# Quantized and plain causal attention blocks, each followed by top-two experts

A Trainium2 kernel in Tile, and a series of changes to it. Each change is traced through the code, then its result is given.

The kernel takes two batches of 512 tokens through an attention block with quantized weights, a top-two LoRA expert layer, a second attention block and the expert layer again. The second attention works on 32 pairs of heads: in iteration `n` of the main loop `maxima` finds the row maxima of pair `n`, `maxima_in` puts those of pair `n - 1` into the query buffer, and `probabilities` handles pair `n - 2`. `weighted_b` takes a finished group of two pairs one iteration after its last probabilities, and `fill` advances a generator called `side` that carries projections, output and expert work between these steps. Queries rotate through five `qs` buffers and keys through two `ks` buffers, all allocated once and overwritten in place. Semaphore waits come from the order in which the code accesses each tile, and inside the loop PE is scheduled by hand.

## The inputs

The reference program's inputs, by name, type and shape:

~~~text
L0_attn_a_hidden_states: float32 [2, 512, 512]
L0_attn_a_q_codes: int32 [512, 4096]
L0_attn_a_q_scales: float32 [4, 4096]
L0_attn_a_k_codes: int32 [512, 1024]
L0_attn_a_k_scales: float32 [4, 1024]
L0_attn_a_v_codes: int32 [512, 1024]
L0_attn_a_v_scales: float32 [4, 1024]
L0_attn_a_o_codes: int32 [4096, 512]
L0_attn_a_o_scales: float32 [32, 512]
L0_attn_b_Wq: float32 [512, 512]
L0_attn_b_Wk: float32 [512, 128]
L0_attn_b_Wv: float32 [512, 128]
L0_attn_b_Wo: float32 [512, 512]
L0_ffn_gate_w: float32 [8, 512]
L0_ffn_lora_A: float32 [8, 64, 512]
L0_ffn_lora_B: float32 [8, 512, 64]
~~~

## The kernel

This version passes the check below.

~~~python
from contextlib import ExitStack
import numpy as np
import concourse.bass as bass
import concourse.tile as tile
from concourse import mybir
from concourse.bass import ts
from concourse.masks import make_causal_mask, make_identity
from concourse._compat import with_exitstack
F32 = mybir.dt.float32
I32 = mybir.dt.int32
F32R = mybir.dt.float32r
AF = mybir.ActivationFunctionType
ALU = mybir.AluOpType
AX = mybir.AxisListType
PSUM = bass.MemoryType.PSUM
P = 128
B, S, DM = 2, 512, 512
NT = S // P
NC = DM // P
A_NH, A_NKV, A_HD = 32, 8, 128
A_G = A_NH // A_NKV
U = 512
B_NH, B_NKV, B_HD = 32, 8, 16
B_G = B_NH // B_NKV
STRIP = 32
NE, RANK = 8, 64
EPS = 1e-5
MASK = -1e30
@with_exitstack
def kernel_body(
    ctx: ExitStack,
    tc: tile.TileContext,
    x_in: bass.AP,
    q_codes: bass.AP,
    q_scales: bass.AP,
    k_codes: bass.AP,
    k_scales: bass.AP,
    v_codes: bass.AP,
    v_scales: bass.AP,
    o_codes: bass.AP,
    o_scales: bass.AP,
    wq_b: bass.AP,
    wkv_b: bass.AP,
    wo_b: bass.AP,
    gate_w: bass.AP,
    lora_a: bass.AP,
    lora_b: bass.AP,
    rope_a: bass.AP,
    rope_b: bass.AP,
    out: bass.AP,
):
    nc = tc.nc
    const = ctx.enter_context(tc.tile_pool(name="const", bufs=1))
    big = ctx.enter_context(tc.tile_pool(name="big", bufs=2))
    small = ctx.enter_context(tc.tile_pool(name="small", bufs=4))
    x = {}
    def load_x(which, b, pool, tag):
        xb = pool.tile([P, NT, DM], F32, tag=tag, name=f"x_{which}_{b}")
        for t in range(NT):
            nc.sync.dma_start(xb[:, t, :], x_in[b, ts(t, P), :])
            x[b, t] = xb[:, t, :]
    ident = const.tile([P, P], F32, tag="ident", name="ident")
    make_identity(nc, ident)
    mask = const.tile([P, P], F32, tag="mask", name="mask")
    make_causal_mask(nc, mask, MASK)
    tri = const.tile([P, S], F32, tag="tri", name="tri")
    nc.gpsimd.memset(tri[:, : S - P], 0.0)
    nc.gpsimd.tensor_copy(tri[:, S - P :], mask)
    eps = const.tile([P, 1], F32, tag="eps", name="eps")
    nc.gpsimd.memset(eps, EPS)
    root = const.tile([P, 1], F32, tag="root", name="root")
    nc.scalar.activation(root, eps, AF.Sqrt)
    order = const.tile([P, NE], F32, tag="order", name="order")
    for e in range(NE):
        nc.gpsimd.memset(order[:, e : e + 1], float(NE - e))
    def norm_transposed(b, which, pool, tag, take=None):
        var = small.tile([P, NT, 2], F32, tag="mv", name=f"mv_{which}_{b}")
        for t in range(NT):
            st = small.tile([P, 6], F32, tag="st", name=f"st_{which}_{b}_{t}")
            nc.vector.bn_stats(st, x[b, t])
            nc.vector.bn_aggr(var[:, t, :], st)
        std = small.tile([P, NT], F32, tag="std", name=f"std_{which}_{b}")
        nc.scalar.activation(std, var[:, :, 1], AF.Sqrt, bias=eps)
        rstd = small.tile([P, NT], F32, tag="rstd", name=f"rstd_{which}_{b}")
        nc.vector.reciprocal(rstd, std)
        xT = None if take else xtp.tile([P, NC, S], F32, tag="xnT", name=f"xnT_{which}_{b}")
        for t in range(NT):
            xn = x[b, t] if take else lnp.tile([P, DM], F32, tag="xn", name=f"xn_{which}_{b}_{t}")
            nc.vector.tensor_scalar(
                xn, x[b, t], var[:, t, 0:1], rstd[:, t : t + 1], ALU.subtract, ALU.mult
            )
            pt = pool.tile([P, NC, P], F32, tag=tag, name=f"pxT_{which}_{b}_{t}")
            for c in range(NC):
                nc.tensor.transpose(pt[:, c, :], xn[:, ts(c, P)], ident)
            if take:
                take(t, pt)
            else:
                nc.scalar.copy(xT[:, :, ts(t, P)], pt)
        return xT
    homes, banks, lora = {}, [], {}
    def place(kind, shape, name):
        if kind == "bank":
            pool, tag = banks[0]
            banks.append(banks.pop(0))
        else:
            pool, tag = homes[kind]
        return pool.tile(shape, F32, tag=tag, name=name)
    gw = const.tile([P, NC, STRIP], F32, tag="gw", name="gw")
    nc.gpsimd.memset(gw, 0.0)
    fold = const.tile([P, NE], F32, tag="fold", name="fold")
    nc.vector.tensor_reduce(
        fold, ident.rearrange("p (c e) -> p e c", e=STRIP)[:, :NE, :], AX.X, ALU.add
    )
    gate = ctx.enter_context(tc.tile_pool(name="gate", bufs=1))
    def load_lora(pool, tags):
        for k, src in (("a", lora_a), ("b", lora_b)):
            if k in tags:
                lora[k] = pool.tile([P, NC, DM], F32, tag=tags[k], name=f"lora_{k}")
                nc.sync.dma_start(lora[k], src.rearrange("(c p) n -> p c n", p=P))
    def halves(src, hi, lo):
        nc.scalar.copy(hi, src)
        nc.vector.tensor_tensor(lo, src, hi.bitcast(F32), ALU.subtract)
    MM = 0.9
    def norm_parts(b, which):
        var = small.tile([P, NT, 2], F32, tag="mv", name=f"mv_{which}_{b}")
        for t in range(NT):
            st = small.tile([P, 6], F32, tag="st", name=f"st_{which}_{b}_{t}")
            nc.vector.bn_stats(st, x[b, t])
            nc.vector.bn_aggr(var[:, t, :], st)
        std = small.tile([P, NT], F32, tag="std", name=f"std_{which}_{b}")
        nc.scalar.activation(std, var[:, :, 1], AF.Sqrt, bias=eps)
        rstd = small.tile([P, NT], F32, tag="rstd", name=f"rstd_{which}_{b}")
        nc.vector.reciprocal(rstd, std)
        yield 7.0
        xT = place("xT", [P, NC, S], f"xnT_{which}_{b}")
        for t in range(NT):
            xn = place("xn", [P, DM], f"xn_{which}_{b}_{t}")
            nc.vector.tensor_scalar(
                xn, x[b, t], var[:, t, 0:1], rstd[:, t : t + 1], ALU.subtract, ALU.mult
            )
            pt = place("bank", [P, NC, P], f"pxT_{which}_{b}_{t}")
            for c in range(NC):
                nc.tensor.transpose(pt[:, c, :], xn[:, ts(c, P)], ident)
            nc.scalar.copy(xT[:, :, ts(t, P)], pt)
            yield MM
        return xT
    def experts(b, which, store):
        xT = yield from norm_parts(b, which)
        nm = f"{which}_{b}"
        def st(tag, n=1):
            return gate.tile([P, NT, n], F32, tag=tag, name=f"{tag}_{nm}")
        def each(a):
            return a.to_broadcast([P, NT, NE])
        pg = place("bank", [P, S], f"pg_{nm}")
        for c in range(NC):
            nc.tensor.matmul(pg[ts(c, STRIP)], gw[:, c, :], xT[:, c, :], start=True, stop=True)
        shares = place("xn", [P, S], f"shares_{nm}")
        nc.scalar.copy(shares, pg)
        yield MM
        hT = place("hT", [P, NC, S], f"hT_{nm}")
        def ranks(er):
            ph = place("bank", [P, S], f"ph_{nm}_{er}")
            for c in range(NC):
                nc.tensor.matmul(
                    ph, lora["a"][:, c, ts(er, P)], xT[:, c, :], start=(c == 0), stop=(c == NC - 1)
                )
                if c == NC - 1:
                    nc.scalar.copy(hT[:, er, :], ph)
                yield MM
        yield from ranks(0)
        lg = place("bank", [P, NT, NE], f"lg_{nm}")
        for t in range(NT):
            nc.tensor.matmul(lg[:, t, :], shares[:, ts(t, P)], fold, start=True, stop=True)
        mx, pr, den, rden = st("gmx"), st("gp", NE), st("gden"), st("grden")
        nc.vector.tensor_reduce(mx, lg, AX.X, ALU.max)
        nc.vector.tensor_tensor(pr, lg, each(mx), ALU.subtract)
        nc.scalar.activation(pr, pr, AF.Exp)
        nc.vector.tensor_reduce(den, pr, AX.X, ALU.add)
        nc.vector.reciprocal(rden, den)
        nc.vector.tensor_tensor(pr, pr, each(rden), ALU.mult)
        yield MM
        best, hot = [], []
        left = pr
        for n in range(2):
            m, key, km, oh = st(f"m{n}"), st(f"key{n}", NE), st(f"km{n}"), st(f"oh{n}", NE)
            nc.vector.tensor_reduce(m, left, AX.X, ALU.max)
            nc.vector.tensor_tensor(key, left, each(m), ALU.is_equal)
            nc.vector.tensor_tensor(
                key, key, order.unsqueeze(1).to_broadcast([P, NT, NE]), ALU.mult
            )
            nc.vector.tensor_reduce(km, key, AX.X, ALU.max)
            nc.vector.tensor_tensor(oh, key, each(km), ALU.is_equal)
            best.append(m)
            hot.append(oh)
            if n == 0:
                left = st("left", NE)
                nc.vector.scalar_tensor_tensor(left, oh, -2.0, pr, ALU.mult, ALU.add)
        tot, rtot, w = st("tot"), st("rtot"), st("gw", NE)
        nc.vector.tensor_tensor(tot, best[0], best[1], ALU.add)
        nc.vector.reciprocal(rtot, tot)
        nc.vector.tensor_tensor(w, hot[0], hot[1], ALU.add)
        nc.vector.tensor_tensor(w, w, pr, ALU.mult)
        nc.vector.tensor_tensor(w, w, each(rtot), ALU.mult)
        for er in range(1, NC):
            yield from ranks(er)
        for t in range(NT):
            we = place("we", [P, NE, RANK], f"we_{nm}_{t}")
            nc.gpsimd.tensor_copy(we, w[:, t, :].unsqueeze(2).to_broadcast([P, NE, RANK]))
            wef = we.rearrange("p e r -> p (e r)")
            tp = place("bank", [P, NC, P], f"wT_{nm}_{t}")
            for er in range(NC):
                nc.tensor.transpose(tp[:, er, :], wef[:, ts(er, P)], ident)
            part = hT[:, :, ts(t, P)]
            nc.vector.tensor_tensor(part, part, tp, ALU.mult)
            yield MM
        for t in range(NT):
            py = place("bank", [P, DM], f"py_{nm}_{t}")
            for c in range(NC):
                nc.tensor.matmul(
                    py, hT[:, c, ts(t, P)], lora["b"][:, c, :], start=(c == 0), stop=(c == NC - 1)
                )
                if c == NC - 1:
                    nc.vector.tensor_tensor(x[b, t], x[b, t], py, ALU.add)
                    if store:
                        nc.sync.dma_start(out[b, ts(t, P), :], x[b, t])
                yield MM
    with ExitStack() as actx:
        xp = actx.enter_context(tc.tile_pool(name="xa", bufs=1))
        kvp = actx.enter_context(tc.tile_pool(name="kv", bufs=4))
        tabs = actx.enter_context(tc.tile_pool(name="tabs", bufs=1))
        rp = actx.enter_context(tc.tile_pool(name="rope", bufs=2))
        qtp = actx.enter_context(tc.tile_pool(name="qT", bufs=4))
        pp = actx.enter_context(tc.tile_pool(name="p", bufs=2))
        ptp = actx.enter_context(tc.tile_pool(name="pT", bufs=2))
        atp = actx.enter_context(tc.tile_pool(name="attnT", bufs=2))
        accp = actx.enter_context(tc.tile_pool(name="acc", bufs=1))
        wkvp = actx.enter_context(tc.tile_pool(name="wkv", bufs=2))
        wpool = actx.enter_context(tc.tile_pool(name="w", bufs=4))
        ps_tp = actx.enter_context(tc.tile_pool(name="ps_tp", bufs=2, space=PSUM))
        ps_o = actx.enter_context(tc.tile_pool(name="ps_o", bufs=2, space=PSUM))
        ps_mm = actx.enter_context(tc.tile_pool(name="ps_mm", bufs=2, space=PSUM))
        ps_sc = actx.enter_context(tc.tile_pool(name="ps_sc", bufs=2, space=PSUM))
        def own_scales(scales, rows, what):
            sc = rp.tile([P, P], F32, tag="own", name=f"rows_{what}")
            nc.sync.dma_start(sc[:rows], scales.rearrange("u (r d) -> (u r) d", d=P))
            tp = ps_o.tile([P, P], F32, tag="o", name=f"ps_s_{what}")
            nc.tensor.transpose(tp[:, :rows], sc[:rows], ident[:rows, :rows])
            own = tabs.tile([P, P], F32, tag=f"s{what}", name=f"s_{what}")
            nc.vector.tensor_copy(own[:, :rows], tp[:, :rows])
            return own
        def whole(codes, u, what, pool=wpool, gpsimd=False):
            cd = big.tile([P, NC * U], I32, tag="big", name=f"codes_{what}_{u}")
            nc.sync.dma_start(cd, codes[u])
            w = pool.tile([P, NC, U], F32R, tag="w", name=f"w_{what}_{u}")
            wf = w.rearrange("p c n -> p (c n)")
            if gpsimd:
                nc.gpsimd.tensor_scalar(wf, cd, -8.0, 1.0, ALU.add, ALU.mult)
            else:
                nc.scalar.activation(wf, cd, AF.Copy, bias=-8.0)
            return w
        wkv, xh, xl, own = {}, {}, {}, {}
        load_x("a", 0, ptp, "pT")
        own["k"] = own_scales(k_scales, 2 * 4 * NC, "k")
        wkv["k"] = whole(k_codes, 0, "k", wkvp, gpsimd=True)
        own["q"] = own_scales(q_scales, 8 * 4 * NC, "q")
        wq = {0: whole(q_codes, 0, "q")}
        load_x("a", 1, ptp, "pT")
        def two_parts(b):
            xh[b] = xp.tile([P, NC, S], F32R, tag=f"xh{b}", name=f"xh_{b}")
            xl[b] = xp.tile([P, NC, S], F32R, tag=f"xl{b}", name=f"xl_{b}")
            norm_transposed(
                b, "a", ps_tp, "tp",
                lambda t, pt: halves(pt, xh[b][:, :, ts(t, P)], xl[b][:, :, ts(t, P)]),
            )
        two_parts(0)
        tab = tabs.tile([P, 2, S], F32, tag="tab", name="tab")
        nc.sync.dma_start(tab, rope_a)
        own["v"] = own_scales(v_scales, 2 * 4 * NC, "v")
        wkv["v"] = whole(v_codes, 0, "v", wkvp, gpsimd=True)
        two_parts(1)
        so = own_scales(o_scales, A_NH * NC, "o")
        acc = {b: accp.tile([P, NC, S], F32, tag=f"acc{b}", name=f"acc_{b}") for b in range(B)}
        def projected(kind, w, u, h, b, nm):
            r = rp.tile([P, S], F32, tag=f"r{kind}", name=f"r_{nm}")
            for c in range(NC):
                ps = ps_mm.tile([P, S], F32, tag="mm", name=f"ps_{nm}_{c}")
                nc.tensor.matmul(ps, w[:, c, ts(h, A_HD)], xh[b][:, c, :], start=True, stop=False)
                nc.tensor.matmul(ps, w[:, c, ts(h, A_HD)], xl[b][:, c, :], start=False, stop=True)
                n = (u * NC + c) * 4 + h
                s = own[kind][:, n : n + 1]
                if c == 0:
                    nc.scalar.activation(r, ps, AF.Copy, scale=s)
                else:
                    nc.vector.scalar_tensor_tensor(r, ps, s, r, ALU.mult, ALU.add)
                yield
            return r
        def rotated(dst, kind, w, u, h, b, nm):
            r = yield from projected(kind, w, u, h, b, nm)
            rs = rp.tile([P, S], F32, tag=f"rs{kind}", name=f"rs_{nm}")
            nc.vector.tensor_tensor(rs[0:64], r[64:128], tab[64:128, 1, :], ALU.mult)
            nc.vector.tensor_tensor(rs[64:128], r[0:64], tab[0:64, 1, :], ALU.mult)
            nc.gpsimd.tensor_tensor(r, r, tab[:, 0, :], ALU.mult)
            nc.gpsimd.tensor_tensor(dst, r, rs, ALU.add)
            yield
        def values_of(dst, w, u, h, b, nm):
            r = yield from projected("v", w, u, h, b, nm)
            tp = ps_tp.tile([P, NT, P], F32, tag="tp", name=f"tp_{nm}")
            for t in range(NT):
                nc.tensor.transpose(tp[:, t, :], r[:, ts(t, P)], ident)
            nc.scalar.copy(dst, tp)
            yield
        def softmaxed(prs, qT, kT, nm):
            for i in range(NT):
                n = (i + 1) * P
                if i % 2 == 0:
                    den = small.tile([P, 2], F32, tag="den", name=f"den_{nm}_{i}")
                sc = ps_sc.tile([P, S], F32, tag="sc", name=f"sc_{nm}_{i}")
                nc.tensor.matmul(sc[:, :n], qT[:, ts(i, P)], kT[:, :n], start=True, stop=True)
                nmx = small.tile([P, 1], F32, tag="nmx", name=f"nmx_{nm}_{i}")
                nc.vector.tensor_tensor_reduce(
                    sc[:, :n], sc[:, :n], tri[:, S - n :], -(A_HD**-0.5), 3e38,
                    ALU.add, ALU.min, nmx,
                )
                pr = pp.tile([P, n], F32, tag=f"p{i}", name=f"p_{nm}_{i}")
                nc.scalar.activation(
                    pr, sc[:, :n], AF.Exp, bias=nmx, scale=-1.0,
                    accum_out=den[:, i % 2 : i % 2 + 1],
                )
                prs.append(pr)
                if i % 2:
                    rden = small.tile([P, 2], F32, tag="rden", name=f"rden_{nm}_{i}")
                    nc.vector.reciprocal(rden, den)
                    for j in (i - 1, i):
                        nc.gpsimd.tensor_scalar(
                            prs[j], prs[j], rden[:, j % 2 : j % 2 + 1], 1.0, ALU.mult, ALU.mult
                        )
                yield
        def weighted(ah, al, prs, v, nm):
            pT = ptp.tile([P, NT, S], F32, tag="pT", name=f"pT_{nm}")
            for i in range(NT):
                tp = ps_tp.tile([P, NT, P], F32, tag="tp", name=f"tp_{nm}_{i}")
                for j in range(i + 1):
                    nc.tensor.transpose(tp[:, j, :], prs[i][:, ts(j, P)], ident)
                nc.scalar.copy(pT[:, 0 : i + 1, ts(i, P)], tp[:, 0 : i + 1, :])
                yield
            av = ps_tp.tile([P, S], F32, tag="tp", name=f"av_{nm}")
            for j in range(NT):
                nc.tensor.matmul(
                    av[:, j * P :], v[:, j, :], pT[:, j, j * P :], start=(j == 0), stop=(j == NT - 1)
                )
            halves(av, ah, al)
            yield
        def output(w, h, head, b, ah, al, nm):
            for n in range(NC):
                ps = ps_o.tile([P, S], F32, tag="o", name=f"ps_o_{nm}_{n}")
                nc.tensor.matmul(ps, w[:, h, ts(n, P)], ah, start=True, stop=False)
                nc.tensor.matmul(ps, w[:, h, ts(n, P)], al, start=False, stop=True)
                s, to = so[:, head * NC + n : head * NC + n + 1], acc[b][:, n, :]
                if head == 0:
                    nc.scalar.activation(to, ps, AF.Copy, scale=s)
                elif n == 0:
                    part = rp.tile([P, S], F32, tag="part", name=f"part_{nm}")
                    nc.scalar.activation(part, ps, AF.Copy, scale=s)
                    nc.gpsimd.tensor_tensor(to, to, part, ALU.add)
                else:
                    nc.vector.scalar_tensor_tensor(to, ps, s, to, ALU.mult, ALU.add)
                yield
        def in_turn(*stages):
            stages = list(stages)
            while stages:
                stages = [st for st in stages if next(st, stages) is not stages]
        def added(b):
            for t in range(NT):
                tp = place("bank", [P, NC, P], f"px_{b}_{t}")
                for n in range(NC):
                    nc.tensor.transpose(tp[:, n, :], acc[b][:, n, ts(t, P)], ident)
                nc.vector.tensor_tensor(
                    x[b, t], x[b, t], tp.rearrange("p n f -> p (n f)"), ALU.add
                )
                yield
        def paired(stage):
            for _ in range(4):
                next(stage, None)
                next(stage, None)
                yield
        kTs, vs = {}, {}
        def keys_values(g):
            u, h = divmod(g, 4)
            if g == 4:
                wkv["k"] = whole(k_codes, u, "k", wkvp)
                wkv["v"] = whole(v_codes, u, "v", wkvp)
            for b in range(B):
                kTs[g, b] = kvp.tile([P, S], F32, tag="kT", name=f"kT_{g}_{b}")
                vs[g, b] = kvp.tile([P, NT, P], F32, tag="v", name=f"v_{g}_{b}")
                yield from rotated(kTs[g, b], "k", wkv["k"], u, h, b, f"k_{g}_{b}")
                yield from values_of(vs[g, b], wkv["v"], u, h, b, f"v_{g}_{b}")
        def chain(*stages):
            for stage in stages:
                yield from stage
        def some(stage, n):
            for _ in range(n):
                next(stage, None)
                yield
        more = keys_values(0)
        in_turn(some(more, 5))
        units = [(g, b, h) for g in range(A_NKV) for b in range(B) for h in range(A_G)]
        wo, qTs, prs, ats = {}, {}, {}, {}
        for n in range(len(units) + 4):
            turn = []
            def at(lag):
                if 0 <= n - lag < len(units):
                    g, b, h = units[n - lag]
                    return (g, b, h, f"{g}_{b}_{h}")
            if at(3):
                g, b, h, nm = at(3)
                ats[g, b, h] = [
                    atp.tile([P, S], F32R, tag=f"a{k}", name=f"a{k}_{nm}") for k in "hl"
                ]
                turn.append(weighted(*ats[g, b, h], prs.pop((g, b, h)), vs[g, b], nm))
            if at(0):
                g, b, h, nm = at(0)
                if (b, h) == (0, 0):
                    if g:
                        wq[g] = whole(q_codes, g, "q")
                    wo[g] = whole(o_codes, g, "o")
                    after = keys_values(g + 1) if g + 1 < A_NKV else iter(())
                    more = chain(more, after)
                qTs[g, b, h] = qtp.tile([P, S], F32, tag="qT", name=f"qT_{nm}")
                turn.append(rotated(qTs[g, b, h], "q", wq[g], g, h, b, f"q_{nm}"))
            if at(4):
                g, b, h, nm = at(4)
                turn.append(output(wo[g], h, g * A_G + h, b, *ats.pop((g, b, h)), nm))
            if at(2):
                g, b, h, nm = at(2)
                prs[g, b, h] = []
                turn.append(softmaxed(prs[g, b, h], qTs.pop((g, b, h)), kTs[g, b], nm))
            turn.append(some(more, 3 + (units[min(n, 63)][0] == 0)))
            if n == 60:
                nc.sync.dma_start(gw[:, :, :NE], gate_w)
                load_lora(wkvp, {"a": "w", "b": "w"})
                for b in range(B):
                    load_x("r", b, big, "big")
                homes.update(xT=(wpool, "w"), hT=(wpool, "w"), xn=(rp, "rq"), we=(rp, "rsq"))
                banks[:] = [(ps_mm, "mm"), (ps_sc, "sc")]
                early = chain(added(0), experts(0, "f1", False))
            if n >= 64:
                turn.append(paired(early))
            in_turn(*turn)
        in_turn(added(1), early)
    xtp = ctx.enter_context(tc.tile_pool(name="xnT", bufs=2))
    w2 = ctx.enter_context(tc.tile_pool(name="w2", bufs=1))
    load_lora(w2, {"a": "la"})
    wq2 = w2.tile([P, NC, DM], F32, tag="wq2", name="wq2")
    nc.sync.dma_start(wq2, wq_b.rearrange("(c p) n -> p c n", p=P))
    wkv2 = w2.tile([P, NC, 256], F32, tag="wkv2", name="wkv2")
    nc.sync.dma_start(wkv2, wkv_b.rearrange("(c p) n -> p c n", p=P))
    tabb = w2.tile([P, NT, 4, B_HD], F32, tag="tabb", name="tabb")
    nc.sync.dma_start(tabb, rope_b)
    load_lora(w2, {"b": "lb"})
    wo2 = w2.tile([P, NC, DM], F32, tag="wo2", name="wo2")
    for sp in range(4):
        for par in range(2):
            at = sp * STRIP + par * B_HD
            for kh in range(2):
                nc.sync.dma_start(
                    wo2[at : at + B_HD, 2 * kh : 2 * kh + 2, :],
                    wo_b.rearrange("(k s g r d) n -> k s r d g n", k=2, s=4, g=2, r=2)[kh, sp, par],
                )
    HALF, HM = P // 2, P // 2 + 2
    NQ = 5
    qs = [w2.tile([P, 2, S], F32, tag=f"qs{n}", name=f"qs_{n}") for n in range(NQ)]
    ks = [w2.tile([P, 4, S], F32, tag=f"ks{n}", name=f"ks_{n}") for n in range(2)]
    mmp = [w2.tile([P, NT, HM], F32R, tag=f"mm{n}", name=f"mm_{n}") for n in range(2)]
    vpads = [
        w2.tile([P, NT, 2, 4, STRIP], F32, tag=f"vpad{n}", name=f"vpad_{n}") for n in range(B)
    ]
    for pad in (*ks, *qs, *vpads, *(mm.bitcast(F32) for mm in mmp)):
        nc.gpsimd.memset(pad, 0.0)
    for pad in ks:
        for sp in range(4):
            at = (1 - sp % 2) * HALF
            nc.gpsimd.memset(pad[at : at + 2, sp, :], -1.0)
    for pad in vpads:
        for t in range(NT):
            for kh in range(2):
                nc.gpsimd.memset(pad[:, t, kh, :, B_HD : B_HD + 1], 1.0)
    temps = ctx.enter_context(tc.tile_pool(name="temps", bufs=4))
    wep = ctx.enter_context(tc.tile_pool(name="we", bufs=2))
    bp = ctx.enter_context(tc.tile_pool(name="b", bufs=1))
    hp = ctx.enter_context(tc.tile_pool(name="hT", bufs=1))
    hlp = ctx.enter_context(tc.tile_pool(name="hl", bufs=1))
    dram = ctx.enter_context(tc.tile_pool(name="dram", bufs=2, space=bass.MemoryType.DRAM))
    ptp = ctx.enter_context(tc.tile_pool(name="pT2", bufs=6))
    ps_x = ctx.enter_context(tc.tile_pool(name="ps_x", bufs=6, space=PSUM))
    ps_f = ctx.enter_context(tc.tile_pool(name="ps_f", bufs=2, space=PSUM))
    homes.update(xT=(xtp, "xnT"), xn=(temps, "t"), hT=(hp, "hT"), we=(wep, "we"))
    ALONE, BESIDE = [(ps_x, "x")], [(ps_f, "f")]
    banks[:] = ALONE
    def rope_heads(ps, nh, t, first, nm):
        hd = B_HD // 2
        src = ps.rearrange("p (h d) -> p h d", d=B_HD)
        rc = temps.tile([P, B_NH, B_HD], F32, tag="t", name=f"rc_{nm}")
        rs = temps.tile([P, B_NH, B_HD], F32, tag="t", name=f"rs_{nm}")
        cos, sin = tabb[:, t, first : first + 1, :], tabb[:, t, first + 1 : first + 2, :]
        nc.vector.tensor_tensor(rc[:, :nh], src, cos.to_broadcast([P, nh, B_HD]), ALU.mult)
        for to, of in ((0, hd), (hd, 0)):
            nc.vector.tensor_tensor(
                rs[:, :nh, to : to + hd],
                src[:, :, of : of + hd],
                sin[:, :, to : to + hd].to_broadcast([P, nh, hd]),
                ALU.mult,
            )
        turned = temps.tile([P, B_NH * B_HD], F32, tag="rot", name=f"rot_{nm}", bufs=2)
        nc.gpsimd.tensor_tensor(
            turned[:, : nh * B_HD].rearrange("p (b d h) -> p b h d", d=B_HD, h=B_NKV),
            rc[:, :nh].rearrange("p (b h) d -> p b h d", h=B_NKV),
            rs[:, :nh].rearrange("p (b h) d -> p b h d", h=B_NKV),
            ALU.add,
        )
        return turned
    qTs, khls = {}, {}
    def projections(b):
        xT = yield from norm_parts(b, "b")
        v = vpads[b]
        khl = khls[b] = bp.tile([P, 2, S], F32R, tag="khl", name=f"khl_{b}")
        def keys_turned(t, rk):
            tp = place("bank", [P, P], f"tpk_{b}_{t}")
            nc.tensor.transpose(tp, rk[:, :P], ident)
            halves(tp, khl[:, 0, ts(t, P)], khl[:, 1, ts(t, P)])
        old = None
        for t in range(NT):
            nm = f"b_{b}_{t}"
            pkv = place("bank", [P, DM], f"pkv_{nm}")
            for c in range(NC):
                nc.tensor.matmul(
                    pkv[:, :256], xT[:, c, ts(t, P)], wkv2[:, c, :], start=(c == 0), stop=(c == NC - 1)
                )
                if c == 1:
                    yield MM
            rk = rope_heads(pkv[:, 0:128], B_NKV, t, 0, f"k{nm}")
            for kh in range(2):
                nc.scalar.copy(
                    v[:, t, kh, :, :B_HD],
                    pkv[:, 128 + kh * 64 : 192 + kh * 64].rearrange("p (s d) -> p s d", d=B_HD),
                )
            if old:
                keys_turned(*old)
            old = t, rk
            yield MM
        qT = qTs[b] = bp.tile([P, NC, S], F32, tag=f"qT{b}", name=f"qT_{b}")
        def queries_turned(t, rq):
            tp = place("bank", [P, NC, P], f"tpq_{b}_{t}")
            for c in range(NC):
                nc.tensor.transpose(tp[:, c, :], rq[:, ts(c, P)], ident)
            nc.scalar.copy(qT[:, :, ts(t, P)], tp)
        for t in range(NT):
            nm = f"b_{b}_{t}"
            pq = place("bank", [P, DM], f"pq_{nm}")
            for c in range(NC):
                nc.tensor.matmul(
                    pq, xT[:, c, ts(t, P)], wq2[:, c, :], start=(c == 0), stop=(c == NC - 1)
                )
                if c == 0 and t == 0:
                    keys_turned(*old)
                if c == NC - 1:
                    rq = rope_heads(pq, B_NH, t, 2, f"q{nm}")
                yield MM
            if t:
                queries_turned(*old)
                yield 0.5
            old = t, rq
        yield 3 * MM
        queries_turned(*old)
    pairs = [
        (b, kh, g, pr) for b in range(B) for kh in range(2) for g in range(B_G) for pr in range(2)
    ]
    LEAD = 2
    mms, nums, oNs, pTs = {}, {}, {}, {}
    dens = {}
    def spread(hl, nm, order):
        to = dram.tile([4, P, S], F32, tag=f"spread{nm[0]}", name=f"spread_{nm}")
        for twice in range(2):
            nc.sync.dma_start(
                to[order[twice]].rearrange("n r s -> r n s"), hl.bitcast(F32)
            )
        return to.rearrange("n (d h) s -> (n d) h s", h=B_NKV)
    kparts, qparts = {}, {}
    def keys_in(b, kh):
        if kh == 0:
            kparts[b] = spread(khls[b], f"k_{b}", (slice(0, 4, 2), slice(1, 4, 2)))
        for h in range(2):
            nc.sync.dma_start(
                ks[kh][ts(h, HALF), h : 4 : 2, :], kparts[b][:, kh * 4 + h : kh * 4 + 4 : 2, :]
            )
    def queries_halved(p):
        b, kh, g, _ = pairs[p]
        hl = hlp.tile([P, 2, S], F32R, tag="hl", name=f"hl_{p}")
        src = qTs[b][:, kh * 2 + g // 2, :]
        nc.scalar.copy(hl[:, 0, :], src)
        nc.gpsimd.tensor_tensor(hl[:, 1, :], src, hl[:, 0, :].bitcast(F32), ALU.subtract)
        to = spread(hl, f"q_{p}", (slice(0, 2), slice(2, 4)))
        for n in range(4):
            qparts[p + n] = to
    def queries_in(p):
        _, _, g, pr = pairs[p]
        of = qparts.pop(p)
        for h in range(2):
            nc.sync.dma_start(qs[p % NQ][ts(h, HALF), h, :], of[:, (g % 2) * 4 + pr * 2 + h, :])
    def maxima():
        for p, (b, kh, g, pr) in enumerate(pairs):
            q, k = qs[p % NQ].bitcast(F32R), ks[kh].bitcast(F32R)
            top = small.tile([P, NT, 2], F32, tag="top", name=f"top_{p}")
            two, three, one = (
                [ps_x.tile([P, S], F32, tag="x", name=f"sc_b_{p}_{i}_{h}") for h in range(2)]
                for i in (2, 3, 1)
            )
            parts = []
            for i in (2, 0, 3, 1):
                n = (i + 1) * P
                for h in range(2):
                    part = (two[h][:, 384:], one[h][:, :n], two[h][:, :n], three[h])[i]
                    parts.append((i, n, h, part))
                    rows = ts(h, HALF)
                    nc.tensor.matmul(
                        part, q[rows, h, ts(i, P)], k[rows, pr * 2 + h, :n], start=True, stop=True
                    )
            for i, n, h, part in parts:
                nc.vector.tensor_tensor_reduce(
                    part, part, tri[:, S - n :], 1.0, -3e38, ALU.add, ALU.max, top[:, i, h : h + 1]
                )
            mm = mms[p] = mmp[p % len(mmp)]
            for h in range(2):
                at = (1 - h) * HALF
                nc.gpsimd.tensor_copy(mm[:, :, at], top[:, :, h])
                nc.gpsimd.tensor_tensor(
                    mm[:, :, at + 1], top[:, :, h], mm[:, :, at].bitcast(F32), ALU.subtract
                )
            yield
    def maxima_in(p):
        mm = mms.pop(p).bitcast(F32)
        tp = ps_x.tile([P, S], F32, tag="x", name=f"tpm_{p}")
        for t in range(NT):
            nc.tensor.transpose(tp[:HM, ts(t, P)], mm[:, t, :], ident)
        for h in range(2):
            rows = slice((1 - h) * HALF, (1 - h) * HALF + 2)
            nc.scalar.copy(qs[p % NQ][rows, h, :].bitcast(F32R), tp[rows, :])
    due = []
    def probabilities():
        for p, (b, kh, g, pr) in enumerate(pairs):
            q, k = qs[p % NQ].bitcast(F32R), ks[kh].bitcast(F32R)
            for tiles in ((0,), (1,), (3, 2)):
                wide = sum(S - j * P for j in tiles)
                for h in range(2):
                    sp = pr * 2 + h
                    st = ps_x.tile([P, S], F32, tag="x", name=f"st_b_{p}_{tiles[0]}_{h}")
                    pT = ptp.tile(
                        [P, wide], F32, tag=f"pT{wide}", name=f"pT_b_{p}_{tiles[0]}_{h}",
                        bufs=5 if wide == S else 8,
                    )
                    at = 0
                    for j in tiles:
                        n = S - j * P
                        nc.tensor.matmul(
                            st[:, at : at + n], k[:, sp, ts(j, P)], q[:, h, j * P :],
                            start=True, stop=True,
                        )
                        pTs[b, kh, g, j, sp] = pT[:, at : at + n]
                        at += n
                    nc.scalar.activation(pT, st[:, :wide], AF.Exp)
                    diag = pT[:, : len(tiles) * P].rearrange("p (m n) -> p m n", n=P)
                    nc.gpsimd.affine_select(
                        diag, diag, [[0, len(tiles)], [1, P]], ALU.is_ge, 0.0,
                        base=0, channel_multiplier=-1,
                    )
                if pr == 1:
                    for j in sorted(tiles):
                        pT4 = [pTs.pop((b, kh, g, j, n)) for n in range(4)]
                        due.append((p + LEAD + 1, (b, kh, g, j, pT4)))
                yield
    def weighted_b(b, kh, g, j, pT):
        first, last = j == 0, j == NT - 1
        if first:
            nums[b, kh, g] = ps_x.tile([P, S], F32, tag="x", name=f"num_b_{b}_{kh}_{g}")
        for sp in range(4):
            nc.tensor.matmul(
                nums[b, kh, g][ts(sp, STRIP), j * P :], vpads[b][:, j, kh, sp, :], pT[sp],
                start=first, stop=last,
            )
        if not last:
            return
        c, par = kh * 2 + g // 2, g % 2
        if par == 0:
            got = oNs[b, c] = bp.tile([P, S], F32, tag="oN", name=f"oN_b_{b}_{c}", bufs=6)
        else:
            got = temps.tile([P, S], F32, tag="t", name=f"o1_b_{b}_{c}")
        nc.scalar.copy(got, nums.pop((b, kh, g)))
        row, pair = (c % 2) * 2 + par, (b, kh)
        if row == 0:
            dens[pair] = bp.tile([P, S], F32, tag=f"dens{kh}", name=f"dens_b_{b}_{kh}")
            nc.gpsimd.memset(dens[pair], 1.0)
        nc.sync.dma_start(dens[pair][row:P:STRIP, :], got[B_HD:P:STRIP, :])
        if par == 1:
            for sp in range(4):
                at = sp * STRIP
                nc.sync.dma_start(oNs[b, c][at + B_HD : at + STRIP, :], got[at : at + B_HD, :])
        if row == 3:
            quotients.append(divided(b, kh))
    quotients, ready = [], set()
    def divided(b, kh):
        for _ in range(2):
            yield MM
        rden = temps.tile([P, S], F32, tag="t", name=f"rden_b_{b}_{kh}")
        for n in range(2):
            part = ts(n, S // 2)
            nc.vector.reciprocal(rden[:, part], dens[b, kh][:, part])
            yield MM
        for n in range(2):
            c = kh * 2 + n
            rb = temps.tile([P, S], F32, tag="t", name=f"rb_b_{b}_{c}")
            nc.vector.stream_shuffle(rb, rden, [n * 2 + par for par in range(2) for _ in range(B_HD)])
            yield MM
            nc.vector.tensor_tensor(oNs[b, c], oNs[b, c], rb, ALU.mult)
            ready.add((b, c))
    def output_b(b, cs):
        while not all((b, c) in ready for c in cs):
            yield MM
        for i in range(NT):
            po = place("bank", [P, DM], f"po_{b}_{i}_{cs[0]}")
            for c in cs:
                nc.tensor.matmul(
                    po, oNs[b, c][:, ts(i, P)], wo2[:, c, :], start=(c == cs[0]), stop=(c == cs[-1])
                )
                if c == cs[-1]:
                    nc.vector.tensor_tensor(x[b, i], x[b, i], po, ALU.add)
                yield MM
    def run(*stages):
        stages = list(stages)
        while stages:
            stages = [st for st in stages if next(st, stages) is not stages]
    def chain(*stages):
        for st in stages:
            yield from st
    def parts(stage, n):
        for _ in range(n):
            next(stage, None)
    later, now = experts(1, "f1", False), projections(0)
    parts(later, 6)
    while next(now, None) is not None:
        parts(now, 1)
        parts(later, 1)
    for kh in range(2):
        keys_in(0, kh)
    queries_halved(0)
    for p in range(3):
        queries_in(p)
    parts(later, 14)
    ms, ps = maxima(), probabilities()
    total = len(pairs)
    half = total // 2
    banks[:] = BESIDE
    side = chain(later, projections(1))
    pace, left = 3.2, 0.0
    def fill(share):
        nonlocal left
        left += pace * share
        while left > 0:
            got = next(side, None)
            if got is None:
                left = 0.0
            else:
                left -= got
    for n in range(total + LEAD + 1):
        with tc.manual_schedule(engines={mybir.EngineType.PE}):
            if n == half - 3:
                run(side)
                keys_in(1, 0)
            if n == half - 1:
                side = output_b(0, (0, 1))
                pace, left = 1.2, 0.0
            if n == half + LEAD:
                keys_in(1, 1)
            if n == half + LEAD + 4:
                side = chain(side, output_b(0, (2, 3)), experts(0, "f2", True))
                pace, left = 3.2, 0.0
            if n == total - 2:
                side = chain(output_b(1, (0, 1)), side)
                pace, left = 4.5, 0.0
            for _ in range(3):
                quotients[:] = [q for q in quotients if next(q, None) is not None]
            if n % 4 == 1 and n + 3 < total:
                queries_halved(n + 3)
            if 0 < n and n + 2 < total:
                queries_in(n + 2)
            fill(0.1)
            while due and due[0][0] <= n:
                weighted_b(*due.pop(0)[1])
            if n < total:
                next(ms)
            for part in range(3):
                fill((0.5, 0.2, 0.2)[part])
                if part == 2 and 1 <= n <= total:
                    maxima_in(n - 1)
                if LEAD <= n < total + LEAD:
                    next(ps)
    banks[:] = ALONE
    while due:
        weighted_b(*due.pop(0)[1])
    run(*quotients)
    parts(side, 6)
    run(output_b(1, (2, 3)))
    run(side, experts(1, "f2", True))
def _rope_a():
    f4 = np.float32
    inv = (f4(1.0) / f4(10000.0) ** (np.arange(0, A_HD, 2, dtype=f4) / f4(A_HD))).astype(f4)
    f = np.arange(S, dtype=f4)[:, None] * inv[None, :]
    cos, sin = np.cos(f.astype(np.float64)).T, np.sin(f.astype(np.float64)).T
    c, s = np.concatenate([cos, cos]), np.concatenate([sin, -sin])
    return np.ascontiguousarray(np.stack([c, s], axis=1).astype(f4))
def _rope_b():
    f4 = np.float32
    theta, factor, hi, lo, length = f4(500000.0), f4(32.0), f4(4.0), f4(1.0), f4(1024.0)
    idx = np.arange(0, B_HD, 2, dtype=f4) / f4(B_HD)
    freq = (f4(1.0 / (2.0 * np.pi)) * theta ** (-idx)).astype(f4)
    low, high = f4(1.0 / 1024.0), f4(4.0 / 1024.0)
    scaled = np.where(freq < low, freq / factor, freq)
    smooth = np.clip((length * freq - lo) / (hi - lo), f4(0.0), f4(1.0))
    mid = (f4(1.0) - smooth) * (freq / factor) + smooth * freq
    freq = np.where((freq >= low) & (freq <= high), mid, scaled).astype(f4)
    phase = (f4(2.0 * np.pi) * np.arange(S, dtype=f4))[:, None] * freq[None, :]
    cos, sin = np.cos(phase.astype(np.float64)), np.sin(phase.astype(np.float64))
    c, s = np.concatenate([cos, cos], axis=1), np.concatenate([-sin, sin], axis=1)
    scale = B_HD**-0.5
    tab = np.stack([c, s, c * scale, s * scale], axis=1).astype(f4)
    return np.ascontiguousarray(tab.reshape(NT, P, 4, B_HD).transpose(1, 0, 2, 3))
def _codes_in(codes, split):
    a = codes.reshape(NC, P, -1, U)
    if split:
        a = a.reshape(NC, P, -1, 4, A_HD // 2, 2).swapaxes(4, 5)
    return a.reshape(NC, P, -1, U).transpose(2, 1, 0, 3).reshape(-1, P, NC * U)
def _scales_in(scales, split):
    a = scales
    if split:
        a = a.reshape(NC, -1, 4, A_HD // 2, 2).swapaxes(3, 4)
    return a.reshape(NC, -1, U).transpose(1, 0, 2).reshape(-1, NC * U)
def kernel(**inputs):
    import concourse.bacc as _bacc
    from concourse.bass_utils import run_bass_kernel_spmd as _run
    a = {name: np.asarray(v) for name, v in inputs.items()}
    pa, pb, pf = "L0_attn_a_", "L0_attn_b_", "L0_ffn_"
    laid = {"x": a[pa + "hidden_states"]}
    for w in "qkv":
        laid[w + "_codes"] = _codes_in(a[f"{pa}{w}_codes"], w != "v")
        laid[w + "_scales"] = _scales_in(a[f"{pa}{w}_scales"], w != "v")
    laid["o_codes"] = (
        a[pa + "o_codes"].reshape(A_NKV, A_G, P, DM).transpose(0, 2, 1, 3).reshape(A_NKV, P, A_G * DM)
    )
    laid["o_scales"] = a[pa + "o_scales"].reshape(A_NKV, A_G * DM)
    laid["wq_b"] = (
        a[pb + "Wq"].reshape(DM, 2, 4, B_G, B_HD).transpose(0, 1, 3, 2, 4).reshape(DM, DM)
    )
    laid["wkv_b"] = np.concatenate([a[pb + "Wk"], a[pb + "Wv"]], axis=1)
    laid["wo_b"] = a[pb + "Wo"]
    laid["gate_w"] = a[pf + "gate_w"].reshape(NE, NC, P).transpose(2, 1, 0)
    laid["lora_a"] = a[pf + "lora_A"].reshape(NE * RANK, DM).T
    laid["lora_b"] = a[pf + "lora_B"].transpose(0, 2, 1).reshape(NE * RANK, DM)
    laid["rope_a"] = _rope_a()
    laid["rope_b"] = _rope_b()
    nc = _bacc.Bacc("TRN2", target_bir_lowering=False, num_devices=1)
    arrays, args = {}, []
    for name, v in laid.items():
        v = np.ascontiguousarray(v)
        arrays[f"in_{name}_dram"] = v
        args.append(
            nc.dram_tensor(
                f"in_{name}_dram", v.shape, mybir.dt.from_np(v.dtype), kind="ExternalInput"
            ).ap()
        )
    args.append(nc.dram_tensor("out_0_dram", (B, S, DM), F32, kind="ExternalOutput").ap())
    with tile.TileContext(nc) as tc:
        kernel_body(tc, *args)
    r = _run(nc, [arrays], core_ids=[0])
    return r.results[0]["out_0_dram"]
~~~

## The check

Each version is built for the chip and then run in the instruction-level simulator with its race detector on. The run must end, and the outputs must be finite and agree with the reference within bounds. A version can fail by a data race (a PSUM bank conflict among them), a semaphore race, a deadlock, NaN or inf, wrong values, a read of memory that it has not written, or a refusal by the build. The simulator fills memory that was never written with NaN and refuses most reads of bytes that still belong to an earlier tile. Tile gives a tile its slot at its first write; tiles of one tag take their slots in the order in which the code first writes them, while other ready work may be reordered; a deadlock over slots is found when the kernel is built.

## Change 1, to the kernel above

~~~diff
--- before.py
+++ after.py
@@ -491,7 +491,8 @@
     hlp = ctx.enter_context(tc.tile_pool(name="hl", bufs=1))
     dram = ctx.enter_context(tc.tile_pool(name="dram", bufs=2, space=bass.MemoryType.DRAM))
     ptp = ctx.enter_context(tc.tile_pool(name="pT2", bufs=6))
-    ps_x = ctx.enter_context(tc.tile_pool(name="ps_x", bufs=6, space=PSUM))
+    ps_x = ctx.enter_context(tc.tile_pool(name="ps_x", bufs=5, space=PSUM))
+    ps_n = ctx.enter_context(tc.tile_pool(name="ps_n", bufs=1, space=PSUM))
     ps_f = ctx.enter_context(tc.tile_pool(name="ps_f", bufs=2, space=PSUM))
     homes.update(xT=(xtp, "xnT"), xn=(temps, "t"), hT=(hp, "hT"), we=(wep, "we"))
     ALONE, BESIDE = [(ps_x, "x")], [(ps_f, "f")]
@@ -680,7 +681,7 @@
     def weighted_b(b, kh, g, j, pT):
         first, last = j == 0, j == NT - 1
         if first:
-            nums[b, kh, g] = ps_x.tile([P, S], F32, tag="x", name=f"num_b_{b}_{kh}_{g}")
+            nums[b, kh, g] = ps_n.tile([P, S], F32, tag="num", name=f"num_b_{b}_{kh}_{g}")
         for sp in range(4):
             nc.tensor.matmul(
                 nums[b, kh, g][ts(sp, STRIP), j * P :], vpads[b][:, j, kh, sp, :], pT[sp],
@@ -769,7 +770,7 @@
                 left = 0.0
             else:
                 left -= got
-    for n in range(total + LEAD + 1):
+    for n in range(total + LEAD):
         with tc.manual_schedule(engines={mybir.EngineType.PE}):
             if n == half - 3:
                 run(side)
@@ -791,16 +792,15 @@
                 queries_halved(n + 3)
             if 0 < n and n + 2 < total:
                 queries_in(n + 2)
-            fill(0.1)
+            if n < total:
+                next(ms)
             while due and due[0][0] <= n:
                 weighted_b(*due.pop(0)[1])
-            if n < total:
-                next(ms)
             for part in range(3):
-                fill((0.5, 0.2, 0.2)[part])
+                fill(1 / 3)
                 if part == 2 and 1 <= n <= total:
                     maxima_in(n - 1)
-                if LEAD <= n < total + LEAD:
+                if LEAD <= n:
                     next(ps)
     banks[:] = ALONE
     while due:
~~~

The change cuts `ps_x` from six buffers to five, gives the `num` tiles a one-buffer pool `ps_n`, moves `next(ms)` ahead of `weighted_b`, evens out the `fill` shares and shortens the loop by one iteration. Two things are to be checked: whether `maxima` can place its six score tiles in five `ps_x` slots, and whether every `due` entry still reaches `weighted_b` with `ps_n` freed between groups.

`maxima` issues its matmuls in the `i` order `(2, 0, 3, 1)`, so the `two` tiles take slots first, the `three` tiles next and the `one` tiles last. At `n == 0` `later` has made 37 steps and a half-summed `py` tile holds one of the five `x` slots. The other four go to `two` and `three`; `one[0]` waits for `two[0]` and `one[1]` for `two[1]`. Each `two` tile is released by two `tensor_tensor_reduce` calls, whose matmuls precede on PE and which touch no `one` tile, so no circle closes. `st` tiles empty into `pT` tiles, which `weighted_b` still frees before the next group's first `next(ps)`.

`probabilities` yields 3 × 32 = 96 times, and `n` from 2 to 33 makes 96 calls. Odd pair `p` falls due at `p + 3`; pair 31, due at 34, is taken by `while due:` after the loop. One pass pops a group's `j` 0 to 3: the first opens the `num` tile, the last copies it out. The next group's first matmul needs only that copy, so one buffer serves.

Verdict: it passes the check.

Result: the version passed the check.

## Change 2, to the kernel above

~~~diff
--- before.py
+++ after.py
@@ -791,13 +791,14 @@
                 queries_halved(n + 3)
             if 0 < n and n + 2 < total:
                 queries_in(n + 2)
-            fill(0.1)
+            fill(0.4)
             while due and due[0][0] <= n:
                 weighted_b(*due.pop(0)[1])
             if n < total:
                 next(ms)
             for part in range(3):
-                fill((0.5, 0.2, 0.2)[part])
+                if part:
+                    fill(0.3)
                 if part == 2 and 1 <= n <= total:
                     maxima_in(n - 1)
                 if LEAD <= n < total + LEAD:
~~~

The change redistributes each iteration's `fill` shares, placing 0.4 before the `weighted_b` calls, nothing before the first `next(ps)`, and 0.3 before each of the other two. Two things are to be checked: whether tiles that `side` and the main loop draw from shared tags get slots in the new order, and whether `projections(1)` is complete before `keys_in(1, 0)` and `queries_halved` read its results.

Once `banks[:] = BESIDE` is set, `side` draws its PSUM from `ps_f`. One tile is older: `later`, after 37 steps, has written two of four matmuls of a `py` tile in `ps_x`. `fill(0.4)` at `n == 0` grants 1.28, which is two steps of 0.9, so that tile is finished and read before `maxima` opens its six. In `temps`, tag `t` has four buffers. `shares`, `rden` and `rb` can stay live across yields; `weighted_b` opens and reads its `o1` tile in one call, and inside the loop `rope_heads` does so with `rc` and `rs` while no `shares` is live. Either way four are live at most, wherever the fills stand.

The shares sum to 0.4 + 0.3 + 0.3 = 1, so `n` from 0 to 12 grants 13 × 3.2 = 41.6. The rest of `later` costs 5.4 and `projections(1)` 36.4, together 41.8; only the last `queries_turned(*old)` is outstanding. At `n == half - 3`, which is 13, `run(side)` drains it, and `keys_in(1, 0)` and `queries_halved(16)` come after it.

Verdict: it passes the check.

Result: the version passed the check.

## Change 3, on top of change 2

~~~diff
--- before.py
+++ after.py
@@ -574,7 +574,7 @@
     pairs = [
         (b, kh, g, pr) for b in range(B) for kh in range(2) for g in range(B_G) for pr in range(2)
     ]
-    LEAD = 2
+    STEPS, LEAD, HELD = 3, 8, 1
     mms, nums, oNs, pTs = {}, {}, {}, {}
     dens = {}
     def spread(hl, nm, order):
~~~

The change replaces `LEAD = 2` with `STEPS, LEAD, HELD = 3, 8, 1`, so `LEAD` becomes 8 and two further names are defined. Two things are to be checked: whether `ks[0]` holds batch 0's keys until their last read in `probabilities`, given `keys_in(1, 0)` at `n == half - 3`, and whether `qs[p % NQ]` holds pair `p` until `probabilities` has read it.

With `total` 32, `half` is 16, and `ks[0]` serves pairs 0 to 7 of batch 0. `next(ps)` starts at `n == LEAD`, so `probabilities` reads pair `p` at `n == p + 8`, and pairs 5, 6 and 7 at 13, 14 and 15. `keys_in(1, 0)` runs at `n == 13`, above `next(ps)` in the iteration. Those three pairs meet batch 1's keys, which is one fault.

`queries_in(n + 2)` writes `qs[(n + 2) % 5]`. Pair `p` loses its buffer to pair `p + 5` at `n == p + 3`, and to pair `p + 10` at `n == p + 8`, again above `next(ps)`. Pair 0 is read at `n == 8`: `qs[0]` then holds pair 10's queries, and its maximum rows come from `maxima_in(5)` at `n == 6`. This fault starts five iterations before the one in `ks[0]` and hits pairs 0 to 26.

`qs` and `ks` are allocated once and conflicting accesses follow code order, so nothing races. `STEPS` and `HELD` are never read. The probabilities of pairs 0 to 26 come from other heads' queries, and the output is wrong.

Verdict: it gives wrong values.

Result: the version gave wrong values.

~~~text
output 0 (2, 512, 512): relative error 1.616e-01 (under 2e-2 is asked for); farthest at (0, 468, 98): 0.48341864347457886 for 1.6468576192855835
~~~
